# A change to a kernel

A Trainium2 kernel in raw Bass. Each change is traced through the code before it is run; then its result is given, and at the end why.

## The inputs

From the reference program:

~~~python
kernel_name = 'mk_hybrid_d1_jaxref_r8_b96e72'
~~~

The reference program's inputs, by name, type and shape:

~~~text
L0_attn_a_input_data: float32 [16, 256, 128]
L0_attn_a_qk: float32 [128, 128]
L0_attn_a_ov: float32 [128, 128]
L0_attn_b_ln1_g: float32 [128]
L0_attn_b_ln1_b: float32 [128]
L0_attn_b_w_in: float32 [128, 512]
L0_attn_b_w_conv: float32 [256, 4]
L0_attn_b_b_conv: float32 [256]
L0_attn_b_w_xproj: float32 [256, 96]
L0_attn_b_w_dt: float32 [64, 256]
L0_attn_b_b_dt: float32 [256]
L0_attn_b_A_log: float32 [256, 16]
L0_attn_b_Dp: float32 [256]
L0_attn_b_w_out: float32 [256, 128]
L0_attn_b_ln2_g: float32 [128]
L0_attn_b_ln2_b: float32 [128]
L0_attn_b_w_ff1: float32 [128, 512]
L0_attn_b_b_ff1: float32 [512]
L0_attn_b_w_ff2: float32 [512, 128]
L0_attn_b_b_ff2: float32 [128]
L0_ffn_Wg: float32 [128, 8]
L0_ffn_W1: float32 [8, 128, 256]
L0_ffn_W2: float32 [8, 256, 128]
~~~

## The kernel

This version passes the check below. Parts that the changes do not touch are left out, as marked.

~~~python
from contextlib import ExitStack
import concourse.bass as bass
from concourse import mybir
P = 128
ALU = mybir.AluOpType
ACT = mybir.ActivationFunctionType
AX = mybir.AxisListType.X
F32 = mybir.dt.float32
BF16 = mybir.dt.bfloat16
I32 = mybir.dt.int32
EPS = 1e-5
MASKED = -1e30
DIGITS = 15
class Chain:
    def __init__(self, eng, sem):
        self.eng, self.sem = eng, sem
        self.base, self.i, self.per, self.trips, self.k = 0, None, 0, 0, 0
    def loop(self, i, per, trips):
        self.base += self.k
        self.i, self.per, self.trips, self.k = i, per, trips, 0
    def end(self):
        assert self.k == self.per, (self.k, self.per)
        self.base += self.per * self.trips
        self.i, self.k = None, 0
    def step(self, ins):
        ins.then_inc(self.sem, 1)
        self.k += 1
    def wait(self):
        at = self.base + self.k
        self.eng.wait_ge(self.sem, at if self.i is None else self.i * self.per + at)
    def link(self, ins):
        self.step(ins)
        self.wait()
def hybrid_kernel(nc, x_in, qk, ov, ln1_g, ln1_b, w_in, w_conv, b_conv, w_xproj, w_dt, b_dt, A_log, Dp, w_out,
                  ln2_g, ln2_b, w_ff1, b_ff1, w_ff2, b_ff2, Wg, W1, W2, out, routed_in, routed_out):
    B, S, D = x_in.shape
    T = B * S
    NT = T // P
    E = Wg.shape[1]
    F = W1.shape[2]
    FC = F // P
    CAP = max(1, T // E)
    RT = (T + E * (P - 1)) // P
    DI, TAPS = w_conv.shape
    NB = DI // P
    N = A_log.shape[1]
    R = w_dt.shape[0]
    FF = w_ff1.shape[1]
    FFC = FF // P
    G = 512
    NG = T // G
    GT = G // P
    GB = G // S
    PAD = TAPS - 1
    SP_ = S + PAD
    BC3 = 3 * 2 * N
    assert NT * E == 256 and RT % 3 == 0 and BC3 == 96 and S == 2 * P
    with ExitStack() as ctx:
        def sb(name, shape, dt=F32):
            return ctx.enter_context(nc.sbuf_tensor(name, shape, dt))
        def sem(name):
            return ctx.enter_context(nc.semaphore(name))
        bank = [ctx.enter_context(nc.psum_tensor(f"bank{k}", [P, 512], F32)) for k in range(4)]
        decay_ps = ctx.enter_context(nc.psum_tensor("decay_ps", [P, 2, NB, G], F32))
        bank += [decay_ps[:, s, b, :] for s in range(2) for b in range(NB)]
        bank = [b[:, :] for b in bank]
        X = sb("X", [P, NT, D])
# ... lines 68 to 74 left out
        XN = r_zs[:, 0, :].rearrange("p (j d) -> p j d", j=NT)
        Y = r_zs[:, 1, :].rearrange("p (j d) -> p j d", j=NT)
        XA = r_delta[:, 0, :].rearrange("p (j d) -> p j d", j=NT)
        early = r_delta[:, 1, :]
        mask, qk_s, ov_s = early[:, 0:S], early[:, S:S + D], early[:, S + D:S + 2 * D]
# ... lines 80 to 83 left out
        work = sb("work", [P, max(6144, 2048 + B * SP_)])
        def carve(at, *shape):
            n = 1
            for k in shape:
                n *= k
            names = " ".join("abcd"[:len(shape)])
            v = work[:, at:at + n]
            if len(shape) > 1:
                v = v.rearrange(f"p ({names}) -> p {names}", **dict(zip("abcd", shape)))
            return v
        xn_a = carve(0, 2, 2, P)
        xT_a = carve(512, 2, S)
        uv_a = carve(1024, 2, 512)
        sc_a = carve(2048, 2, 384)
        pr_a = carve(2816, 2, 384)
        pT_a = carve(3584, 2, 384)
# ... lines 100 to 128 left out
        ident = sb("ident", [P, P])
# ... lines 130 to 148 left out
        stats = sb("stats", [P, NT, 6])
        mean2 = sb("mean2", [P, NT])
        var4 = sb("var4", [P, NT])
        vv = sb("vv", [P, NT])
        guess = sb("guess", [P, NT], I32)
        t32 = sb("t32", [P, NT])
        rs = sb("rs", [P, NT])
        nmr = sb("nmr", [P, NT])
        rs2 = sb("rs2", [P, NT])
        nmr2 = sb("nmr2", [P, NT])
        nmax = sb("nmax", [P, 2, 2])
        psum_e = sb("psum_e", [P, 2, 2])
        rinv = sb("rinv", [P, 2, 2])
# ... lines 162 to 180 left out
        ones_row = sb("ones_row", [1, P])
        pick = sb("pick", [BC3, 2 * N, P], BF16)
        bc_parts = sb("bc_parts", [BC3, T], BF16)
        s_const = sem("s_const")
        s_passed = sem("s_passed")
        s_zeros = sem("s_zeros")
        s_x = [sem(f"s_x{q}") for q in range(4)]
# ... lines 188 to 192 left out
        a_xn = sem("a_xn")
        a_xT_ps = sem("a_xT_ps")
        a_xT = sem("a_xT")
        a_uv_ps = sem("a_uv_ps")
        a_uv = sem("a_uv")
        a_sc_ps = sem("a_sc_ps")
        a_max = sem("a_max")
        a_exp = sem("a_exp")
        a_pT_ps = sem("a_pT_ps")
        a_pT = sem("a_pT")
        a_out_ps = sem("a_out_ps")
        s_weights_prep = sem("s_weights_prep")
        s_conv_ps = sem("s_conv_ps")
        class Turn:
            def __init__(self, tag):
                self.xs = sem(f"{tag}_xs")
                self.ps = sem(f"{tag}_ps")
                self.xT = sem(f"{tag}_xT")
# ... lines 211 to 240 left out
        m_z = sem("m_z")
# ... lines 242 to 271 left out
        def col(v, axis=1):
            return v.unsqueeze(axis)
        def over_tiles(v):
            return col(v, 2).broadcast_to([P, E, NT])
        def over_experts(v):
            return col(v, 1).broadcast_to([P, E, NT])
        def by_tile(v):
            return v.rearrange("p e j -> p j e")
        def tokens_of(g, n):
            return bass.ds(g * G + n // N * G, G)
        def rows(routed, i):
            return routed[bass.ds(i * (3 * P), 3 * P), :].rearrange("(k p) d -> p k d", p=P)
        def apart(eng, semaphore, value):
            eng.wait_ge(semaphore, value)
            eng.sem_inc(s_passed, 1)
        block = ctx.enter_context(nc.Block())
        N_WEIGHTS = 19
        @block.sync
        def _(sp):
            for q in range(4):
                a, b = q * NT // 4, (q + 1) * NT // 4
                sp.dma_start(X[:, a:b, :], x_tiles[:, a:b, :]).then_inc(s_x[q], 16)
            sp.dma_start(qk_s[:, :], qk).then_inc(s_attn_w, 16)
            sp.dma_start(ov_s[:, :], ov).then_inc(s_attn_w, 16)
            def experts(n):
                sp.dma_start(W1s, W1.rearrange("e d f -> d e f")).then_inc(s_experts[n], 16)
                for c in range(FC):
                    sp.dma_start(W2s[:, :, c, :], W2[:, c * P:(c + 1) * P, :].rearrange("e p d -> p e d")).then_inc(
                        s_experts[n], 16)
            experts(0)
            def ld(dst, src):
                sp.dma_start(dst, src).then_inc(s_weights, 16)
            with nc.allow_non_contiguous_dma(reason="small weights"):
                ld(Wg_s[:, :], Wg)
                for v, w in ((g1, ln1_g), (b1, ln1_b), (g2, ln2_g), (b2, ln2_b)):
                    ld(v[:, :], w.rearrange("(p a) -> p a", a=1))
                ld(win_s[:, :], w_in)
                ld(wconv_row[0:1, :, :], w_conv.rearrange("(a c) k -> a k c", a=1))
                ld(bconv_s[:, :], b_conv.rearrange("(b p) -> p b", p=P))
                ld(wx_s[:, :, :], w_xproj.rearrange("(b p) r -> p b r", p=P))
                ld(wdt_s[:, :], w_dt)
                ld(bdt_s[:, :], b_dt.rearrange("(b p) -> p b", p=P))
                ld(Aneg[:, :, :], A_log.rearrange("(b p) n -> p b n", p=P))
                ld(Dp_s[:, :], Dp.rearrange("(b p) -> p b", p=P))
                ld(wout_s[:, :, :], w_out.rearrange("(b p) d -> p b d", p=P))
                ld(wff1_s[:, :], w_ff1)
                ld(bff1_s[:, :], b_ff1.rearrange("(c p) -> p c", p=P))
                ld(wff2_s[:, :, :], w_ff2.rearrange("(c p) d -> p c d", p=P))
                ld(bff2_s[0:1, :], b_ff2.rearrange("(a d) -> a d", a=1))
            sp.wait_ge(s_zeros, 1)
            sp.dma_start(routed_in.rearrange("(k p) d -> p k d", p=P),
                         col(Y[:, 0, :]).broadcast_to([P, RT, D])).then_inc(s_routed_clear, 16)
            def routed_tiles(f):
                def store(i):
                    sp.wait_ge(f.y, i + 2)
                    sp.dma_start(rows(routed_out, i), ry).then_inc(f.stored, 16)
                sp.sem_inc(f.stored, 16)
                with sp.Fori(0, RT // 3) as i:
                    store(i)
            routed_tiles(ffn[0])
            sp.wait_ge(c_gated, NG + 1)
            experts(1)
            routed_tiles(ffn[1])
            for q in range(4):
                a, b = q * NT // 4, (q + 1) * NT // 4
                sp.wait_ge(ffn[1].added, q + 1)
                sp.dma_start(out_tiles[:, a:b, :], X[:, a:b, :]).then_inc(s_out, 16)
            sp.wait_ge(s_out, 64)
        @block.gpsimd
        def _(pool):
            ch = Chain(pool, g_chain)
            pool.memset(Y[:, 0, :], 0.0).then_inc(s_zeros, 1)
            ch.step(pool.memset(ident[:, :], 0.0))
            ch.step(pool.memset(below_b[:, :], 1.0))
            ch.step(pool.memset(mask[:, :], 0.0))
            ch.step(pool.memset(resets[:, :, :], 1.0))
            ch.step(pool.memset(pick[:, :, :], 0.0))
            ch.step(pool.memset(ones_b[:, :], 1.0))
# ... lines 350 to 354 left out
            ch.step(pool.iota(digits[:, :, :], [[0, 2], [1, 3]], base=1, channel_multiplier=0))
            ch.link(pool.iota(kk[:, :, :], [[1, RT], [0, E]], base=0, channel_multiplier=0,
                              allow_small_or_imprecise_dtypes=True))
            ch.step(pool.affine_select(out=ident[:, :], in_=ident[:, :], compare_op=ALU.not_equal, fill=1.0, base=0,
                                       pattern=[[-1, P]], channel_multiplier=1))
            ch.step(pool.affine_select(out=below_b[:, :], in_=below_b[:, :], compare_op=ALU.is_gt, fill=0.0, base=0,
                                       pattern=[[1, P]], channel_multiplier=-1))
            ch.step(pool.affine_select(out=mask[:, P:S], in_=mask[:, P:S], compare_op=ALU.is_ge, fill=MASKED, base=0,
                                       pattern=[[-1, P]], channel_multiplier=1))
            ch.step(pool.memset(resets[:, :, 0:1], 0.0))
            blocks = same_expert[:, :].rearrange("p (e j) -> p e j", j=NT)
            ch.step(pool.affine_select(out=blocks, in_=blocks, compare_op=ALU.is_ge, fill=0.0, base=0,
                                       pattern=[[-NT, P // NT], [0, NT]], channel_multiplier=1))
            ch.wait()
            ch.step(pool.affine_select(out=blocks, in_=blocks, compare_op=ALU.is_ge, fill=0.0, base=NT - 1,
                                       pattern=[[NT, P // NT], [0, NT]], channel_multiplier=-1))
# ... lines 371 to 405 left out
        def _(act):
            ch = Chain(act, a_chain)
            A = nc.scalar.activation
            act.wait_ge(s_const, 1)
            act.preload_act_table(ACT.Exp)
            with act.Fori(0, B // 2) as i:
                for s in range(2):
                    act.wait_ge(a_uv_ps, i * 2 + (s + 1))
                    A(uv_a[:, s], bank[2 + s], ACT.Copy).then_inc(a_uv, 1)
                for s in range(2):
                    act.wait_ge(a_max, i * 4 + (2 * s + 2))
                    A(pr_a[:, s, 0:P], sc_a[:, s, 0:P], ACT.Exp, scale=-1.0, bias=nmax[:, s, 0:1],
                      accum_out=psum_e[:, s, 0:1])
                    A(pr_a[:, s, P:P + S], sc_a[:, s, P:P + S], ACT.Exp, scale=-1.0, bias=nmax[:, s, 1:2],
                      accum_out=psum_e[:, s, 1:2]).then_inc(a_exp, 1)
            def route_ffn(f):
                act.sem_inc(f.copied, 2)
                act.sem_inc(f.logits, 2)
                with act.Fori(0, NG // 2) as i:
                    for s in range(2):
                        apart(act, f.turn.xs, i * 2 + (s + 1))
                        A(XN[:, bass.ds(i * (2 * GT) + s * GT, GT), :], xs[:, s], ACT.Copy).then_inc(f.copied, 1)
                    for s in range(2):
                        act.wait_ge(f.logits, i * 2 + (s + 1))
                        act.wait_ge(f.turn.ps, i * 2 + (s + 3))
                        A(xsT[:, s], bank[s], ACT.Copy).then_inc(f.turn.xT, 1)
                act.wait_ge(f.shifted, 1)
                A(pe, pe, ACT.Exp).then_inc(f.exps, 1)
                act.preload_act_table(ACT.Gelu)
                def load(i):
                    act.dma_start(xin, rows(routed_in, i)).then_inc(f.loaded, 16)
                def tiles(i):
                    for s in range(3):
                        act.wait_ge(f.h_ps, i * 3 + (s + 1))
                        A(rh[:, s], bank[s][:, 0:F], ACT.Gelu).then_inc(f.h, 1)
                act.wait_ge(f.scattered, 16 * NT)
                load(0)
                with act.Fori(0, RT // 3 - 1) as i:
                    act.wait_ge(f.x_ps, i + 1)
                    load(i + 1)
                    tiles(i)
                tiles(RT // 3 - 1)
# ... lines 448 to 491 left out
            with act.Fori(0, NG // 2) as i:
                for s in range(2):
                    if s == 0:
                        act.wait_ge(c_gated, NG + 1)
                    apart(act, p_xa, i * 2 + (s + 1))
                    A(ygs[:, s], xm[:, :, bass.ds(i * (2 * G) + s * G, G)], ACT.Copy).then_inc(p_yg, 1)
                    for q in range(GT):
                        j = i * (2 * GT) + (s * GT + q)
# ... lines 500 to 509 left out
        def _(dve):
            V = nc.vector
            ch = Chain(dve, v_chain)
            def rsqrt(w, r, at):
                g, t = guess[:, at], t32[:, at]
                ch.link(V.tensor_scalar(g, w.bitcast(I32), 1, None, ALU.logical_shift_right))
                ch.link(V.tensor_scalar(r.bitcast(I32), g, -1.0, float(0x5f3759df), ALU.mult, ALU.add))
                for _ in range(4):
                    ch.link(V.scalar_tensor_tensor(out=t, in0=r, scalar=-0.5, in1=r, op0=ALU.mult, op1=ALU.mult))
                    ch.link(V.tensor_tensor(t, t, w, ALU.mult))
                    ch.link(V.scalar_tensor_tensor(out=r, in0=t, scalar=1.5, in1=r, op0=ALU.add, op1=ALU.mult))
            def norm_factors(j0=0, j1=NT):
                st, at = stats[:, j0:j1, :], slice(j0, j1)
                ch.step(V.tensor_tensor(mean2[:, at], st[:, :, 1], st[:, :, 4], ALU.add))
                ch.step(V.tensor_tensor(var4[:, at], st[:, :, 1], st[:, :, 4], ALU.subtract))
                ch.link(V.tensor_tensor(t32[:, at], st[:, :, 2], st[:, :, 5], ALU.add))
                ch.link(V.tensor_tensor(var4[:, at], var4[:, at], var4[:, at], ALU.mult))
                ch.link(V.scalar_tensor_tensor(out=var4[:, at], in0=t32[:, at], scalar=4.0 / D, in1=var4[:, at],
                                               op0=ALU.mult, op1=ALU.add))
                ch.link(V.tensor_scalar(vv[:, at], var4[:, at], 0.25, EPS, ALU.mult, ALU.add))
                rsqrt(vv[:, at], rs[:, at], at)
                ch.link(V.scalar_tensor_tensor(out=nmr[:, at], in0=mean2[:, at], scalar=-0.5, in1=rs[:, at],
                                               op0=ALU.mult, op1=ALU.mult))
            def one(tile, j):
                return tile[:, bass.ds(j, 1), :].rearrange("p a d -> p (a d)")
            def tile_stats(tile, j):
                return V.bn_stats(one(stats, j), one(tile, j))
            def normed(dst, src, j, r, m):
                return V.tensor_scalar(dst, one(src, j), r[:, bass.ds(j, 1)], m[:, bass.ds(j, 1)], ALU.mult, ALU.add)
            for j in range(NT):
                if j % (NT // 4) == 0:
                    dve.wait_ge(s_x[j * 4 // NT], 16)
                ch.step(tile_stats(X, j))
            ch.wait()
            norm_factors()
            dve.wait_ge(s_const, 1)
            with dve.Fori(0, B // 2) as i:
                for s in range(2):
                    for k in range(2):
                        last = normed(xn_a[:, s, k, :], X, i * 4 + (2 * s + k), rs, nmr)
                    last.then_inc(a_xn, 1)
                for s in range(2):
                    dve.wait_ge(a_xT_ps, i * 2 + (s + 1))
                    V.tensor_copy(xT_a[:, s], bank[s][:, 0:S]).then_inc(a_xT, 1)
                for s in range(2):
                    apart(dve, a_sc_ps, i * 2 + (s + 1))
                    V.tensor_tensor_reduce(sc_a[:, s, 0:P], bank[4 + s][:, 0:P], mask[:, P:S], -1.0 / D ** 0.5,
                                           3e38, ALU.add, ALU.min, nmax[:, s, 0:1]).then_inc(a_max, 1)
                    V.tensor_tensor_reduce(sc_a[:, s, P:P + S], bank[4 + s][:, P:P + S], mask[:, :], -1.0 / D ** 0.5,
                                           3e38, ALU.add, ALU.min, nmax[:, s, 1:2]).then_inc(a_max, 1)
                for s in range(2):
                    dve.wait_ge(a_pT_ps, i * 2 + (s + 1))
                    V.tensor_copy(pT_a[:, s], bank[s][:, 0:384]).then_inc(a_pT, 1)
                ch.loop(i, 6 + 4, B // 2)
                for s in range(2):
                    dve.wait_ge(a_exp, i * 2 + (s + 1))
                    ch.link(V.reciprocal(rinv[:, s], psum_e[:, s]))
                    dve.wait_ge(a_out_ps, i * 2 + (s + 1))
                    for k in range(2):
                        xt = one(X, i * 4 + (2 * s + k))
                        ch.step(V.scalar_tensor_tensor(out=xt, in0=bank[2 + s][:, k * P:(k + 1) * P],
                                                       scalar=rinv[:, s, k:k + 1], in1=xt, op0=ALU.mult,
                                                       op1=ALU.add))
                ch.wait()
                dve.sem_inc(s_passed, 1)
                for k in range(4):
                    ch.step(tile_stats(X, i * 4 + k))
            ch.end()
            ch.wait()
            def route_ffn(f):
                norm_factors()
                with dve.Fori(0, NG // 2) as i:
                    for s in range(2):
# ... lines 583 to 589 left out
                ch.link(V.tensor_reduce(tl, by_tile(logits), AX, ALU.max))
                V.tensor_tensor(pe, logits, over_experts(tl), ALU.subtract).then_inc(f.shifted, 1)
                dve.wait_ge(f.exps, 1)
                ch.link(V.tensor_reduce(tl, by_tile(pe), AX, ALU.add))
# ... lines 594 to 633 left out
                def before(n, dst):
                    within = bank[0][:, 0:E * NT].rearrange("p (e j) -> p e j", e=E)
                    totals = bank[1][:, 0:E * NT]
                    dve.wait_ge(f.counts, n)
                    flat = incl.rearrange("p e j -> p (e j)")
                    ch.link(V.tensor_tensor_scan(flat, resets[:, :, :].rearrange("p e j -> p (e j)"), totals, 0.0,
                                                 ALU.mult, ALU.add))
                    ch.link(V.tensor_tensor(dst, incl, totals.rearrange("p (e j) -> p e j", e=E), ALU.subtract))
                    ch.link(V.tensor_tensor(dst, dst, within, ALU.add))
# ... lines 643 to 679 left out
                def turned_tiles(i):
                    dve.wait_ge(f.x_ps, i + 1)
                    V.tensor_copy(rxT, bank[6][:, 0:3 * P].rearrange("p (s t) -> p s t", s=3)).then_inc(f.x, 1)
                def tiles(i, more):
                    if more:
                        turned_tiles(i + 1)
                    for s in range(3):
                        dve.wait_ge(f.hT_ps, i * 3 + (s + 1))
                        V.tensor_copy(rhT[:, s], bank[3 + s][:, 0:F]).then_inc(f.hT, 1)
                    dve.wait_ge(f.stored, i * 16 + 16)
                    dve.wait_ge(f.y_ps, i + 1)
                    V.tensor_copy(ry, bank[7][:, 0:3 * P].rearrange("p (s d) -> p s d", s=3)).then_inc(f.y, 1)
# ... lines 692 to 695 left out
            def gathered_quarter(f, q):
                dve.wait_ge(f.gathered[q], 16 * NT // 4)
                for j in range(q * NT // 4, (q + 1) * NT // 4):
                    ch.step(V.scalar_tensor_tensor(out=X[:, j, :], in0=Y[:, j, :], scalar=gate[:, j:j + 1],
                                                   in1=X[:, j, :], op0=ALU.mult, op1=ALU.add))
                ch.wait()
            route_ffn(ffn[0])
            dve.wait_ge(s_weights, 16 * (N_WEIGHTS - 1))
# ... lines 704 to 708 left out
            for b in range(NB):
                for c in range(3):
                    V.tensor_copy(wbc3[:, b, c * 2 * N:(c + 1) * 2 * N], wx_s[:, b, R:R + 2 * N]).then_inc(
                        s_weights_prep, 1)
                V.tensor_scalar(diagD[:, b, :], ident[:, :], Dp_s[:, b:b + 1], None, ALU.mult).then_inc(
                    s_weights_prep, 1)
            ch.link(V.memset(xaT[:, :, 0:PAD], 0.0))
            def norm_of_norm(j0, j1):
                at = slice(j0, j1)
                ch.link(V.tensor_scalar(var4[:, at], var4[:, at], 0.25, None, ALU.mult))
                ch.link(V.tensor_tensor(var4[:, at], var4[:, at], rs[:, at], ALU.mult))
                ch.link(V.tensor_tensor(var4[:, at], var4[:, at], rs[:, at], ALU.mult))
                ch.link(V.tensor_scalar(vv[:, at], var4[:, at], 1.0, EPS, ALU.mult, ALU.add))
                rsqrt(vv[:, at], rs2[:, at], at)
                ch.link(V.tensor_tensor(rs2[:, at], rs2[:, at], rs[:, at], ALU.mult))
                ch.link(V.scalar_tensor_tensor(out=nmr2[:, at], in0=mean2[:, at], scalar=-0.5, in1=rs2[:, at],
                                               op0=ALU.mult, op1=ALU.mult))
            def normed_group(g):
                for q in range(GT):
                    last = normed(xs[:, 0, q, :], X, g * GT + q, rs2, nmr2)
                last.then_inc(m_turn.xs, 1)
                dve.wait_ge(m_turn.ps, g + 1)
                V.tensor_scalar(xaT[:, bass.ds(g * GB, GB), PAD:SP_], bank[0].rearrange("p (q t) -> p q t", q=GB),
                                g1[:, 0:1], b1[:, 0:1], ALU.mult, ALU.add).then_inc(m_turn.xT, 1)
            for q in range(4):
                gathered_quarter(ffn[0], q)
                j0, j1 = q * NT // 4, (q + 1) * NT // 4
                for j in range(j0, j1):
                    ch.step(tile_stats(X, j))
                ch.wait()
                norm_factors(j0, j1)
                norm_of_norm(j0, j1)
                for g in range(q * NG // 4, (q + 1) * NG // 4):
                    normed_group(g)
            with dve.Fori(0, NG // 2) as i:
# ... lines 744 to 766 left out
            def times_B(g, n):
                m = g * N + n
                dve.wait_ge(c_h, m + 1)
                dve.wait_ge(c_B, m + 1)
                V.tensor_tensor(dBu[n % 2], du[:, :, tokens_of(g, n)], col(bank[2]).broadcast_to([P, NB, G]),
                                ALU.mult).then_inc(c_dBu, 1)
            def scan(g, n):
                m = g * N + n
                dve.wait_ge(c_dBu, m + 2)
                dve.wait_ge(c_decay, m + 1)
                dve.wait_ge(c_y, m + 1)
                V.tensor_tensor_scan(h[:, n % 4].rearrange("p b t -> p (b t)"),
                                     decay_ps[:, n % 2].rearrange("p b t -> p (b t)"),
                                     dBu[n % 2].rearrange("p b t -> p (b t)"), 0.0, ALU.mult, ALU.add).then_inc(c_h, 1)
            def gated(g):
                dve.wait_ge(c_y, g * N + (N + 4))
                at = tokens_of(g, 0)
                for b in range(NB):
                    last = V.tensor_tensor(xm[:, b, at], bank[b], zs[:, b, at], ALU.mult)
                last.then_inc(c_gated, 1)
# ... lines 787 to 813 left out
            def normed_group(g):
                for q in range(GT):
                    last = normed(xs[:, 0, q, :], XA, g * GT + q, rs, nmr)
                last.then_inc(d_turn.xs, 1)
            def turned_group(g):
                dve.wait_ge(d_turn.ps, g + 1)
                V.tensor_scalar(xsT[:, 0], bank[0], g2[:, 0:1], b2[:, 0:1], ALU.mult, ALU.add).then_inc(
                    d_turn.xT, 1)
# ... lines 822 to 840 left out
            dense_out(NG - 1, False)
            ch.wait()
            route_ffn(ffn[1])
            for q in range(4):
                gathered_quarter(ffn[1], q)
                dve.sem_inc(ffn[1].added, 1)
        @block.tensor
        def _(pe_):
            mm, tr = nc.tensor.matmul, nc.tensor.transpose
            pe_.wait_ge(s_const, 1)
            pe_.wait_ge(s_attn_w, 32)
            with pe_.Fori(0, B // 2) as i:
                for s in range(2):
                    pe_.wait_ge(a_xn, i * 2 + (s + 1))
                    for k in range(2):
                        last = tr(bank[s][:, k * P:(k + 1) * P], xn_a[:, s, k, :], ident[:, :])
                    last.then_inc(a_xT_ps, 1)
                for s in range(2):
                    pe_.wait_ge(a_xT, i * 2 + (s + 1))
                    mm(bank[2 + s][:, 0:S], qk_s[:, :], xT_a[:, s], start=True, stop=True)
                    for k in range(2):
                        last = mm(bank[2 + s][:, S + k * P:S + (k + 1) * P], xT_a[:, s, k * P:(k + 1) * P],
                                  ov_s[:, :], start=True, stop=True)
                    last.then_inc(a_uv_ps, 1)
                for s in range(2):
                    pe_.wait_ge(a_uv, i * 2 + (s + 1))
                    mm(bank[4 + s][:, 0:P], uv_a[:, s, 0:P], xT_a[:, s, 0:P], start=True, stop=True)
                    mm(bank[4 + s][:, P:P + S], uv_a[:, s, P:S], xT_a[:, s, :], start=True,
                       stop=True).then_inc(a_sc_ps, 1)
                for s in range(2):
                    pe_.wait_ge(a_exp, i * 2 + (s + 1))
                    for k in range(3):
                        last = tr(bank[s][:, k * P:(k + 1) * P], pr_a[:, s, k * P:(k + 1) * P], ident[:, :])
                    last.then_inc(a_pT_ps, 1)
                for s in range(2):
                    pe_.wait_ge(a_pT, i * 2 + (s + 1))
                    v = [uv_a[:, s, S + k * P:S + (k + 1) * P] for k in range(2)]
                    mm(bank[2 + s][:, 0:P], pT_a[:, s, 0:P], v[0], start=True, stop=True)
                    mm(bank[2 + s][:, P:S], pT_a[:, s, P:2 * P], v[0], start=True, stop=False)
                    mm(bank[2 + s][:, P:S], pT_a[:, s, 2 * P:3 * P], v[1], start=False,
                       stop=True).then_inc(a_out_ps, 1)
            pe_.wait_ge(s_weights, 16 * (N_WEIGHTS - 1))
            def route_ffn(f, n):
                pe_.sem_inc(f.turn.ps, 2)
                with pe_.Fori(0, NG // 2) as i:
# ... lines 886 to 898 left out
                def turn(x):
                    for half in range(2):
                        last = tr(bank[4][:, half * P:(half + 1) * P], x[:, half * P:(half + 1) * P], ident[:, :])
                    last.then_inc(f.turned, 1)
# ... lines 903 to 920 left out
                def turned_tiles(i):
                    pe_.wait_ge(f.loaded, i * 16 + 16)
                    for s in range(3):
                        last = tr(bank[6][:, s * P:(s + 1) * P], xin[:, s, :], ident[:, :])
                    last.then_inc(f.x_ps, 1)
# ... lines 926 to 959 left out
            def turned_group(turn, g):
                pe_.wait_ge(turn.xs, g + 1)
                for q in range(GT):
                    last = tr(bank[0][:, q * P:(q + 1) * P], xs[:, 0, q, :], ident[:, :])
                last.then_inc(turn.ps, 1)
            pe_.sem_inc(m_xc, 1)
            pe_.sem_inc(m_z, 1)
            def in_proj(g, more):
                seqs = bass.ds(g * GB, GB)
                pe_.wait_ge(m_turn.xT, g + 1)
                pe_.wait_ge(m_xc, g + 1)
                for b in range(NB):
                    for k in range(TAPS):
                        last = mm(bank[2 + b], wfold[:, k, b * P:(b + 1) * P], xaT[:, seqs, k:k + S],
                                  start=(k == 0), stop=(k == TAPS - 1))
                last.then_inc(m_xc_ps, 1)
                if more:
                    turned_group(m_turn, g + 1)
                pe_.wait_ge(m_z, g + 1)
                for b in range(NB):
                    last = mm(bank[4 + b], win_s[:, DI + b * P:DI + (b + 1) * P], xaT[:, seqs, PAD:SP_],
                              start=True, stop=True)
                last.then_inc(m_z_ps, 1)
            turned_group(m_turn, 0)
            with pe_.Fori(0, NG - 1) as g:
                in_proj(g, True)
            in_proj(NG - 1, False)
            pe_.wait_ge(m_xc, NG + 1)
            pe_.wait_ge(m_z, NG + 1)
            pe_.sem_inc(m_bc, 2)
            pe_.sem_inc(m_raw, 2)
            with pe_.Fori(0, NG // 2) as i:
                def to_dt(s):
                    at = bass.ds(i * (2 * G) + s * G, G)
                    for b in range(NB):
                        last = mm(bank[s][0:R, :], wx_s[:, b, 0:R], xm[:, b, at], start=(b == 0), stop=(b == NB - 1))
                    last.then_inc(m_dt_ps, 1)
                def to_bc(s):
                    at = bass.ds(i * (2 * G) + s * G, G)
                    pe_.wait_ge(m_bc, i * 2 + (s + 1))
                    for b in range(NB):
                        last = mm(bank[2 + s][0:BC3, :], wbc3[:, b, :], xm[:, b, at], start=(b == 0),
                                  stop=(b == NB - 1))
                    last.then_inc(m_bc_ps, 1)
                def to_raw(s):
                    pe_.wait_ge(m_dt, i * 2 + (s + 1))
                    pe_.wait_ge(m_raw, i * 2 + (s + 1))
                    for b in range(NB):
                        last = mm(bank[4 + 2 * s + b], wdt_s[:, b * P:(b + 1) * P], dtT[0:R, s], start=True,
                                  stop=True)
                    last.then_inc(m_raw_ps, 1)
# ... lines 1011 to 1018 left out
            def pick_B(g, n):
                pe_.wait_ge(c_dBu, g * N + (n + 1))
                mm(bank[2], pick[:, n % N, :], bc_parts[:, tokens_of(g, n)], start=True, stop=True).then_inc(c_B, 1)
            def pick_C(g, n):
                if n > 0:
                    pe_.wait_ge(c_C_sb, g * N + n)
                mm(bank[3], pick[:, N + n % N, :], bc_parts[:, tokens_of(g, n)], start=True, stop=True).then_inc(
                    c_C, 1)
            def sum_state(g, n):
                if n == 0:
                    pe_.wait_ge(c_gated, g + 1)
                    for b in range(NB):
                        mm(bank[b], diagD[:, b, :], xm[:, b, tokens_of(g, 0)], start=True, stop=False)
                pe_.wait_ge(c_hC, g * N + (n + 3))
                for b in range(NB):
                    last = mm(bank[b], ident[:, :], h[:, n % 4, b, :], start=False, stop=(n == N - 1))
                last.then_inc(c_y, 1)
# ... lines 1036 to 1083 left out
_INS = ["L0_attn_a_input_data", "L0_attn_a_qk", "L0_attn_a_ov", "L0_attn_b_ln1_g", "L0_attn_b_ln1_b",
# ... lines 1085 to 1088 left out
def kernel(**inputs):
# ... lines 1090 to 1095 left out
    for name in _INS:
        a = _np.ascontiguousarray(inputs[name])
        arrays[f"in_{name}"] = a
        args.append(nc.dram_tensor(f"in_{name}", a.shape, _mybir.dt.from_np(a.dtype), kind="ExternalInput").ap())
# ... lines 1100 to 1102 left out
    args.append(nc.dram_tensor("out_0", shape, _mybir.dt.float32, kind="ExternalOutput").ap())
    for name in ("routed_in", "routed_out"):
        args.append(nc.dram_tensor(name, (rows, shape[2]), _mybir.dt.float32, kind="Internal").ap())
# ... lines 1106 to 1109 left out
~~~

## The check

Each version is built for the chip and then run in the instruction-level simulator with its race detector on. The run must end, and the outputs must be finite and agree with the reference within bounds. A version can fail by a data race, a semaphore race, a deadlock, NaN or inf, wrong values, a read of memory that it has not written, or a refusal by the build. The simulator fills memory that was never written with NaN and refuses most reads of bytes that still belong to an earlier tile. The race detector takes semaphore waits and drains, with what follows from them, as order. Queue order serves between TensorE's matmuls and transposes, except in the row-tile case below; on another engine it does not order a compute instruction's write after an earlier compute instruction's read, whatever the distance. It also counts as data races, when nothing orders them, two engines on one PSUM bank and 32-partition quadrant, reads included; two matmuls from different row tiles of one tiling mode into one bank and quadrant; and two Pool instructions in which different Q7 cores both read or both write the same 16 partitions, the cores being counted from each operand's start partition. A wait on an engine's compute instruction covers its earlier compute instructions. Most reads of SBUF or PSUM bytes last written under another tensor's name are refused, padding included.

## Change 1, to the kernel above

~~~diff
--- before.py
+++ after.py
@@ -149,13 +149,11 @@
         stats = sb("stats", [P, NT, 6])
         mean2 = sb("mean2", [P, NT])
         var4 = sb("var4", [P, NT])
-        vv = sb("vv", [P, NT])
-        guess = sb("guess", [P, NT], I32)
-        t32 = sb("t32", [P, NT])
-        rs = sb("rs", [P, NT])
-        nmr = sb("nmr", [P, NT])
-        rs2 = sb("rs2", [P, NT])
-        nmr2 = sb("nmr2", [P, NT])
+        vv = sb("vv", [P, 2, NT])
+        t32 = sb("t32", [P, 2, NT])
+        factor = sb("factor", [P, 2, NT])
+        offset = sb("offset", [P, 2, NT])
+        rs, nmr, rs2, nmr2 = factor[:, 0], offset[:, 0], factor[:, 1], offset[:, 1]
         nmax = sb("nmax", [P, 2, 2])
         psum_e = sb("psum_e", [P, 2, 2])
         rinv = sb("rinv", [P, 2, 2])
@@ -181,6 +179,7 @@
         ones_row = sb("ones_row", [1, P])
         pick = sb("pick", [BC3, 2 * N, P], BF16)
         bc_parts = sb("bc_parts", [BC3, T], BF16)
+        s_first_const = sem("s_first_const")
         s_const = sem("s_const")
         s_passed = sem("s_passed")
         s_zeros = sem("s_zeros")
@@ -201,6 +200,7 @@
         a_pT_ps = sem("a_pT_ps")
         a_pT = sem("a_pT")
         a_out_ps = sem("a_out_ps")
+        a_fin = sem("a_fin")
         s_weights_prep = sem("s_weights_prep")
         s_conv_ps = sem("s_conv_ps")
         class Turn:
@@ -286,6 +286,8 @@
             eng.sem_inc(s_passed, 1)
         block = ctx.enter_context(nc.Block())
         N_WEIGHTS = 19
+        FIRST = 1
+        ATT_LOOP = (B - 4) // 2
         @block.sync
         def _(sp):
             for q in range(4):
@@ -342,8 +344,13 @@
             ch = Chain(pool, g_chain)
             pool.memset(Y[:, 0, :], 0.0).then_inc(s_zeros, 1)
             ch.step(pool.memset(ident[:, :], 0.0))
+            ch.link(pool.memset(mask[:, :], 0.0))
+            ch.step(pool.affine_select(out=ident[:, :], in_=ident[:, :], compare_op=ALU.not_equal, fill=1.0, base=0,
+                                       pattern=[[-1, P]], channel_multiplier=1))
+            ch.link(pool.affine_select(out=mask[:, P:S], in_=mask[:, P:S], compare_op=ALU.is_ge, fill=MASKED, base=0,
+                                       pattern=[[-1, P]], channel_multiplier=1))
+            pool.sem_inc(s_first_const, 1)
             ch.step(pool.memset(below_b[:, :], 1.0))
-            ch.step(pool.memset(mask[:, :], 0.0))
             ch.step(pool.memset(resets[:, :, :], 1.0))
             ch.step(pool.memset(pick[:, :, :], 0.0))
             ch.step(pool.memset(ones_b[:, :], 1.0))
@@ -355,12 +362,8 @@
             ch.step(pool.iota(digits[:, :, :], [[0, 2], [1, 3]], base=1, channel_multiplier=0))
             ch.link(pool.iota(kk[:, :, :], [[1, RT], [0, E]], base=0, channel_multiplier=0,
                               allow_small_or_imprecise_dtypes=True))
-            ch.step(pool.affine_select(out=ident[:, :], in_=ident[:, :], compare_op=ALU.not_equal, fill=1.0, base=0,
-                                       pattern=[[-1, P]], channel_multiplier=1))
             ch.step(pool.affine_select(out=below_b[:, :], in_=below_b[:, :], compare_op=ALU.is_gt, fill=0.0, base=0,
                                        pattern=[[1, P]], channel_multiplier=-1))
-            ch.step(pool.affine_select(out=mask[:, P:S], in_=mask[:, P:S], compare_op=ALU.is_ge, fill=MASKED, base=0,
-                                       pattern=[[-1, P]], channel_multiplier=1))
             ch.step(pool.memset(resets[:, :, 0:1], 0.0))
             blocks = same_expert[:, :].rearrange("p (e j) -> p e j", j=NT)
             ch.step(pool.affine_select(out=blocks, in_=blocks, compare_op=ALU.is_ge, fill=0.0, base=0,
@@ -406,18 +409,27 @@
         def _(act):
             ch = Chain(act, a_chain)
             A = nc.scalar.activation
-            act.wait_ge(s_const, 1)
             act.preload_act_table(ACT.Exp)
-            with act.Fori(0, B // 2) as i:
-                for s in range(2):
-                    act.wait_ge(a_uv_ps, i * 2 + (s + 1))
-                    A(uv_a[:, s], bank[2 + s], ACT.Copy).then_inc(a_uv, 1)
-                for s in range(2):
-                    act.wait_ge(a_max, i * 4 + (2 * s + 2))
+            def attend(n, c=0):
+                s = (n + c) % 2 if isinstance(n, int) else c % 2
+                def has(k):
+                    return not isinstance(n, int) or 0 <= n + c + k < B
+                if has(0):
+                    act.wait_ge(a_max, (n * 2) + (2 * c + 2))
                     A(pr_a[:, s, 0:P], sc_a[:, s, 0:P], ACT.Exp, scale=-1.0, bias=nmax[:, s, 0:1],
                       accum_out=psum_e[:, s, 0:1])
                     A(pr_a[:, s, P:P + S], sc_a[:, s, P:P + S], ACT.Exp, scale=-1.0, bias=nmax[:, s, 1:2],
                       accum_out=psum_e[:, s, 1:2]).then_inc(a_exp, 1)
+                if has(1):
+                    act.wait_ge(a_uv_ps, n + (c + 2))
+                    A(uv_a[:, 1 - s], bank[3 - s], ACT.Copy).then_inc(a_uv, 1)
+            for n in range(-1, FIRST):
+                attend(n)
+            with act.Fori(0, ATT_LOOP) as i:
+                for c in range(2):
+                    attend(i * 2, FIRST + c)
+            for n in range(FIRST + 2 * ATT_LOOP, B):
+                attend(n)
             def route_ffn(f):
                 act.sem_inc(f.copied, 2)
                 act.sem_inc(f.logits, 2)
@@ -510,26 +522,27 @@
         def _(dve):
             V = nc.vector
             ch = Chain(dve, v_chain)
-            def rsqrt(w, r, at):
-                g, t = guess[:, at], t32[:, at]
-                ch.link(V.tensor_scalar(g, w.bitcast(I32), 1, None, ALU.logical_shift_right))
-                ch.link(V.tensor_scalar(r.bitcast(I32), g, -1.0, float(0x5f3759df), ALU.mult, ALU.add))
-                for _ in range(4):
+            def norm_factors(j0=0, j1=NT, twice=False):
+                st, k = stats[:, j0:j1, :], 2 if twice else 1
+                mean, var = mean2[:, j0:j1], var4[:, j0:j1]
+                v, t, r, o = (x[:, 0:k, j0:j1] for x in (vv, t32, factor, offset))
+                ch.step(V.tensor_tensor(mean, st[:, :, 1], st[:, :, 4], ALU.add))
+                ch.step(V.tensor_tensor(var, st[:, :, 1], st[:, :, 4], ALU.subtract))
+                ch.link(V.tensor_tensor(t[:, 0], st[:, :, 2], st[:, :, 5], ALU.add))
+                ch.link(V.tensor_tensor(var, var, var, ALU.mult))
+                ch.link(V.scalar_tensor_tensor(out=var, in0=t[:, 0], scalar=4.0 / D, in1=var, op0=ALU.mult,
+                                               op1=ALU.add))
+                if twice:
+                    ch.step(V.tensor_scalar(v[:, 1], var, 0.25 * (1 + EPS), EPS * EPS, ALU.mult, ALU.add))
+                ch.link(V.tensor_scalar(v[:, 0], var, 0.25, EPS, ALU.mult, ALU.add))
+                ch.link(V.tensor_scalar(r.bitcast(I32), v.bitcast(I32), 1, None, ALU.logical_shift_right))
+                ch.link(V.tensor_scalar(r.bitcast(I32), r.bitcast(I32), -1.0, float(0x5f3759df), ALU.mult, ALU.add))
+                for _ in range(3):
                     ch.link(V.scalar_tensor_tensor(out=t, in0=r, scalar=-0.5, in1=r, op0=ALU.mult, op1=ALU.mult))
-                    ch.link(V.tensor_tensor(t, t, w, ALU.mult))
+                    ch.link(V.tensor_tensor(t, t, v, ALU.mult))
                     ch.link(V.scalar_tensor_tensor(out=r, in0=t, scalar=1.5, in1=r, op0=ALU.add, op1=ALU.mult))
-            def norm_factors(j0=0, j1=NT):
-                st, at = stats[:, j0:j1, :], slice(j0, j1)
-                ch.step(V.tensor_tensor(mean2[:, at], st[:, :, 1], st[:, :, 4], ALU.add))
-                ch.step(V.tensor_tensor(var4[:, at], st[:, :, 1], st[:, :, 4], ALU.subtract))
-                ch.link(V.tensor_tensor(t32[:, at], st[:, :, 2], st[:, :, 5], ALU.add))
-                ch.link(V.tensor_tensor(var4[:, at], var4[:, at], var4[:, at], ALU.mult))
-                ch.link(V.scalar_tensor_tensor(out=var4[:, at], in0=t32[:, at], scalar=4.0 / D, in1=var4[:, at],
-                                               op0=ALU.mult, op1=ALU.add))
-                ch.link(V.tensor_scalar(vv[:, at], var4[:, at], 0.25, EPS, ALU.mult, ALU.add))
-                rsqrt(vv[:, at], rs[:, at], at)
-                ch.link(V.scalar_tensor_tensor(out=nmr[:, at], in0=mean2[:, at], scalar=-0.5, in1=rs[:, at],
-                                               op0=ALU.mult, op1=ALU.mult))
+                ch.link(V.scalar_tensor_tensor(out=o, in0=col(mean).broadcast_to([P, k, j1 - j0]), scalar=-0.5,
+                                               in1=r, op0=ALU.mult, op1=ALU.mult))
             def one(tile, j):
                 return tile[:, bass.ds(j, 1), :].rearrange("p a d -> p (a d)")
             def tile_stats(tile, j):
@@ -542,40 +555,53 @@
                 ch.step(tile_stats(X, j))
             ch.wait()
             norm_factors()
-            dve.wait_ge(s_const, 1)
-            with dve.Fori(0, B // 2) as i:
-                for s in range(2):
-                    for k in range(2):
-                        last = normed(xn_a[:, s, k, :], X, i * 4 + (2 * s + k), rs, nmr)
-                    last.then_inc(a_xn, 1)
-                for s in range(2):
-                    dve.wait_ge(a_xT_ps, i * 2 + (s + 1))
-                    V.tensor_copy(xT_a[:, s], bank[s][:, 0:S]).then_inc(a_xT, 1)
-                for s in range(2):
-                    apart(dve, a_sc_ps, i * 2 + (s + 1))
+            dve.wait_ge(s_first_const, 1)
+            def attend(n, c=0):
+                s = (n + c) % 2 if isinstance(n, int) else c % 2
+                r = 1 - s
+                def has(k):
+                    return not isinstance(n, int) or 0 <= n + c + k < B
+                if has(-1):
+                    dve.wait_ge(a_pT_ps, n + c)
+                    V.tensor_copy(pT_a[:, r], bank[6 + r][:, 0:384]).then_inc(a_pT, 1)
+                if has(0):
+                    apart(dve, a_sc_ps, n + (c + 1))
                     V.tensor_tensor_reduce(sc_a[:, s, 0:P], bank[4 + s][:, 0:P], mask[:, P:S], -1.0 / D ** 0.5,
                                            3e38, ALU.add, ALU.min, nmax[:, s, 0:1]).then_inc(a_max, 1)
                     V.tensor_tensor_reduce(sc_a[:, s, P:P + S], bank[4 + s][:, P:P + S], mask[:, :], -1.0 / D ** 0.5,
                                            3e38, ALU.add, ALU.min, nmax[:, s, 1:2]).then_inc(a_max, 1)
-                for s in range(2):
-                    dve.wait_ge(a_pT_ps, i * 2 + (s + 1))
-                    V.tensor_copy(pT_a[:, s], bank[s][:, 0:384]).then_inc(a_pT, 1)
-                ch.loop(i, 6 + 4, B // 2)
-                for s in range(2):
-                    dve.wait_ge(a_exp, i * 2 + (s + 1))
-                    ch.link(V.reciprocal(rinv[:, s], psum_e[:, s]))
-                    dve.wait_ge(a_out_ps, i * 2 + (s + 1))
+                if has(2):
+                    dve.wait_ge(a_xT_ps, n + (c + 3))
+                    V.tensor_copy(xT_a[:, s], bank[s][:, 0:S]).then_inc(a_xT, 1)
+                if has(3):
                     for k in range(2):
-                        xt = one(X, i * 4 + (2 * s + k))
-                        ch.step(V.scalar_tensor_tensor(out=xt, in0=bank[2 + s][:, k * P:(k + 1) * P],
-                                                       scalar=rinv[:, s, k:k + 1], in1=xt, op0=ALU.mult,
-                                                       op1=ALU.add))
-                ch.wait()
-                dve.sem_inc(s_passed, 1)
-                for k in range(4):
-                    ch.step(tile_stats(X, i * 4 + k))
+                        last = normed(xn_a[:, r, k, :], X, n * 2 + (2 * (c + 3) + k), rs, nmr)
+                    last.then_inc(a_xn, 1)
+                if has(-1):
+                    dve.wait_ge(a_exp, n + c)
+                    ch.link(V.reciprocal(rinv[:, r], psum_e[:, r]))
+                    dve.wait_ge(a_out_ps, n + c)
+                    for k in range(2):
+                        xt = one(X, n * 2 + (2 * (c - 1) + k))
+                        last = V.scalar_tensor_tensor(out=xt, in0=bank[4 + r][:, k * P:(k + 1) * P],
+                                                      scalar=rinv[:, r, k:k + 1], in1=xt, op0=ALU.mult, op1=ALU.add)
+                        if k == 0:
+                            ch.step(last)
+                    last.then_inc(a_fin, 1)
+                    apart(dve, a_fin, n + (c + 2))
+                    for k in range(2):
+                        ch.step(tile_stats(X, n * 2 + (2 * (c - 1) + k)))
+            for n in range(-3, FIRST):
+                attend(n)
+            with dve.Fori(0, ATT_LOOP) as i:
+                ch.loop(i, 2 * 4, ATT_LOOP)
+                for c in range(2):
+                    attend(i * 2, FIRST + c)
             ch.end()
+            for n in range(FIRST + 2 * ATT_LOOP, B + 1):
+                attend(n)
             ch.wait()
+            dve.wait_ge(s_const, 1)
             def route_ffn(f):
                 norm_factors()
                 with dve.Fori(0, NG // 2) as i:
@@ -713,16 +739,6 @@
                 V.tensor_scalar(diagD[:, b, :], ident[:, :], Dp_s[:, b:b + 1], None, ALU.mult).then_inc(
                     s_weights_prep, 1)
             ch.link(V.memset(xaT[:, :, 0:PAD], 0.0))
-            def norm_of_norm(j0, j1):
-                at = slice(j0, j1)
-                ch.link(V.tensor_scalar(var4[:, at], var4[:, at], 0.25, None, ALU.mult))
-                ch.link(V.tensor_tensor(var4[:, at], var4[:, at], rs[:, at], ALU.mult))
-                ch.link(V.tensor_tensor(var4[:, at], var4[:, at], rs[:, at], ALU.mult))
-                ch.link(V.tensor_scalar(vv[:, at], var4[:, at], 1.0, EPS, ALU.mult, ALU.add))
-                rsqrt(vv[:, at], rs2[:, at], at)
-                ch.link(V.tensor_tensor(rs2[:, at], rs2[:, at], rs[:, at], ALU.mult))
-                ch.link(V.scalar_tensor_tensor(out=nmr2[:, at], in0=mean2[:, at], scalar=-0.5, in1=rs2[:, at],
-                                               op0=ALU.mult, op1=ALU.mult))
             def normed_group(g):
                 for q in range(GT):
                     last = normed(xs[:, 0, q, :], X, g * GT + q, rs2, nmr2)
@@ -736,8 +752,7 @@
                 for j in range(j0, j1):
                     ch.step(tile_stats(X, j))
                 ch.wait()
-                norm_factors(j0, j1)
-                norm_of_norm(j0, j1)
+                norm_factors(j0, j1, twice=True)
                 for g in range(q * NG // 4, (q + 1) * NG // 4):
                     normed_group(g)
             with dve.Fori(0, NG // 2) as i:
@@ -847,38 +862,52 @@
         @block.tensor
         def _(pe_):
             mm, tr = nc.tensor.matmul, nc.tensor.transpose
-            pe_.wait_ge(s_const, 1)
+            pe_.wait_ge(s_first_const, 1)
             pe_.wait_ge(s_attn_w, 32)
-            with pe_.Fori(0, B // 2) as i:
-                for s in range(2):
-                    pe_.wait_ge(a_xn, i * 2 + (s + 1))
+            pe_.sem_inc(a_fin, 2)
+            def attend(n, c=0):
+                s = (n + c) % 2 if isinstance(n, int) else c % 2
+                r = 1 - s
+                def has(k):
+                    return not isinstance(n, int) or 0 <= n + c + k < B
+                if has(-1):
+                    pe_.wait_ge(a_exp, n + c)
+                    for k in range(3):
+                        last = tr(bank[6 + r][:, k * P:(k + 1) * P], pr_a[:, r, k * P:(k + 1) * P], ident[:, :])
+                    last.then_inc(a_pT_ps, 1)
+                if has(2):
+                    pe_.wait_ge(a_xn, n + (c + 3))
                     for k in range(2):
                         last = tr(bank[s][:, k * P:(k + 1) * P], xn_a[:, s, k, :], ident[:, :])
                     last.then_inc(a_xT_ps, 1)
-                for s in range(2):
-                    pe_.wait_ge(a_xT, i * 2 + (s + 1))
-                    mm(bank[2 + s][:, 0:S], qk_s[:, :], xT_a[:, s], start=True, stop=True)
-                    for k in range(2):
-                        last = mm(bank[2 + s][:, S + k * P:S + (k + 1) * P], xT_a[:, s, k * P:(k + 1) * P],
-                                  ov_s[:, :], start=True, stop=True)
-                    last.then_inc(a_uv_ps, 1)
-                for s in range(2):
-                    pe_.wait_ge(a_uv, i * 2 + (s + 1))
+                if has(0):
+                    pe_.wait_ge(a_uv, n + (c + 1))
+                    pe_.wait_ge(a_fin, n + (c + 1))
                     mm(bank[4 + s][:, 0:P], uv_a[:, s, 0:P], xT_a[:, s, 0:P], start=True, stop=True)
                     mm(bank[4 + s][:, P:P + S], uv_a[:, s, P:S], xT_a[:, s, :], start=True,
                        stop=True).then_inc(a_sc_ps, 1)
-                for s in range(2):
-                    pe_.wait_ge(a_exp, i * 2 + (s + 1))
-                    for k in range(3):
-                        last = tr(bank[s][:, k * P:(k + 1) * P], pr_a[:, s, k * P:(k + 1) * P], ident[:, :])
-                    last.then_inc(a_pT_ps, 1)
-                for s in range(2):
-                    pe_.wait_ge(a_pT, i * 2 + (s + 1))
-                    v = [uv_a[:, s, S + k * P:S + (k + 1) * P] for k in range(2)]
-                    mm(bank[2 + s][:, 0:P], pT_a[:, s, 0:P], v[0], start=True, stop=True)
-                    mm(bank[2 + s][:, P:S], pT_a[:, s, P:2 * P], v[0], start=True, stop=False)
-                    mm(bank[2 + s][:, P:S], pT_a[:, s, 2 * P:3 * P], v[1], start=False,
+                if has(-1):
+                    pe_.wait_ge(a_pT, n + c)
+                    v = [uv_a[:, r, S + k * P:S + (k + 1) * P] for k in range(2)]
+                    mm(bank[4 + r][:, 0:P], pT_a[:, r, 0:P], v[0], start=True, stop=True)
+                    mm(bank[4 + r][:, P:S], pT_a[:, r, P:2 * P], v[0], start=True, stop=False)
+                    mm(bank[4 + r][:, P:S], pT_a[:, r, 2 * P:3 * P], v[1], start=False,
                        stop=True).then_inc(a_out_ps, 1)
+                if has(1):
+                    pe_.wait_ge(a_xT, n + (c + 2))
+                    mm(bank[2 + r][:, 0:S], qk_s[:, :], xT_a[:, r], start=True, stop=True)
+                    for k in range(2):
+                        last = mm(bank[2 + r][:, S + k * P:S + (k + 1) * P], xT_a[:, r, k * P:(k + 1) * P],
+                                  ov_s[:, :], start=True, stop=True)
+                    last.then_inc(a_uv_ps, 1)
+            for n in range(-2, FIRST):
+                attend(n)
+            with pe_.Fori(0, ATT_LOOP) as i:
+                for c in range(2):
+                    attend(i * 2, FIRST + c)
+            for n in range(FIRST + 2 * ATT_LOOP, B + 1):
+                attend(n)
+            pe_.wait_ge(s_const, 1)
             pe_.wait_ge(s_weights, 16 * (N_WEIGHTS - 1))
             def route_ffn(f, n):
                 pe_.sem_inc(f.turn.ps, 2)
@@ -985,7 +1014,6 @@
                 in_proj(g, True)
             in_proj(NG - 1, False)
             pe_.wait_ge(m_xc, NG + 1)
-            pe_.wait_ge(m_z, NG + 1)
             pe_.sem_inc(m_bc, 2)
             pe_.sem_inc(m_raw, 2)
             with pe_.Fori(0, NG // 2) as i:
@@ -1002,6 +1030,7 @@
                                   stop=(b == NB - 1))
                     last.then_inc(m_bc_ps, 1)
                 def to_raw(s):
+                    pe_.wait_ge(m_z, NG + 1)
                     pe_.wait_ge(m_dt, i * 2 + (s + 1))
                     pe_.wait_ge(m_raw, i * 2 + (s + 1))
                     for b in range(NB):
~~~

### Trace

1. Hunks in diff order.
 - Buffers: `vv`, `t32` become [P, 2, NT]; `factor`, `offset` replace `rs`, `nmr`, `rs2`, `nmr2`; `guess` goes.
 - Semaphores `s_first_const`, `a_fin`; constants `FIRST`, `ATT_LOOP`.
 - Pool: `ident` and `mask` are built first, then `s_first_const` is raised.
 - ACT, DVE, PE attention: pair loops become a skewed pipeline `attend(n, c)`; transposed probabilities move to banks 6/7, outputs to banks 4/5; `s_const` waits move or go.
 - `norm_factors(twice)` absorbs `rsqrt` and `norm_of_norm`, with 3 Newton rounds.
 - PE: the `m_z` wait moves into `to_raw`.

2. Sizes. `NT * E == 256`, `S == 2 * P` and `RT % 3 == 0` fit E=8, NT=32, B=16 (RT=39), used as the example. `ATT_LOOP` = 6, so the loop covers sequences 1..12 and the epilogue starts at 13. In the loop `has` is always true: largest is 12+3 = 15 < 16, smallest 1-1 = 0. Slot `c % 2` equals (n+c)%2 because n = 2i. Counts match.

3. Pool. Both memsets precede `ch.link(pool.memset(mask...))`, whose wait covers both; both selects precede the second link; then `pool.sem_inc(s_first_const, 1)`. `below_b` is still selected after the `kk` link. Attention reads only `ident` and `mask` of the constants. Do PE and DVE get the others later? Both execute `wait_ge(s_const, 1)` before `route_ffn`. ACT lost its wait, but its first routing work is `apart(act, f.turn.xs, ...)`, raised by DVE after `s_const`. Whether a temporary constant lies in an attention buffer is in left-out allocations.

4. First trips. DVE n=-3: `normed` of sequence 0 into `xn_a[0]`, `a_xn`=1. PE n=-2: waits 1, transposes to bank 0, `a_xT_ps`=1. DVE n=-2: copies to `xT_a[0]`, then normalises sequence 1. PE n=-1: transposes sequence 1, then waits `a_xT`≥1 and writes bank 2 (r=0). ACT n=-1: `a_uv_ps`≥1, copies `bank[3 - s]` with s=1, bank 2, to `uv_a[0]`. PE n=0: `a_xn`≥3 (DVE n=-1), `a_uv`≥1, `a_fin`≥1. Every producer stands earlier.

5. Could a middle trip n deadlock? PE starts on `a_exp`≥n (ACT n-1), then `a_xn`≥n+3 (DVE n-1), `a_uv`≥n+1 (ACT n-1), `a_fin`≥n+1 (sequence n-2, DVE n-1), `a_pT`≥n (first act of DVE n, needing only PE's first transposes), `a_xT`≥n+2 (DVE n-1). DVE n needs `a_sc_ps`≥n+1, `a_xT_ps`≥n+3 and `a_out_ps`≥n, all PE n and all reachable. ACT n needs `a_max`≥2n+2 and `a_uv_ps`≥n+2. No cycle. The last trip n=16 has only `has(-1)` on PE and DVE, and ACT stops at 15 with `a_exp`=16, as needed.

6. PSUM reuse.
 - Bank 4+s: scores n overwrite output n-2. `a_fin` starts at 2 and gains one per sequence, so ≥n+1 means sequences 0..n-2 are finished. Output n-1 overwrites scores n-1: PE's `a_exp`≥n follows `a_max`, hence DVE's reads.
 - Bank 2+r: sequence n+1 overwrites n-1; `a_uv`≥n+1 was waited in the same trip.
 - Banks 0/1: `a_xT`≥n+1 was waited in trip n-1.
 - Banks 6/7: `a_pT` of trip n-1 is ahead of need.
 - Accumulation: the two opening matmuls use `start=True` on disjoint columns. The Trainium skill's PSUM page says `first_mm` clears the bank's bits, not data; column group 0:P is already complete, and only P:S accumulates afterwards. Closed.

7. SBUF reuse.
 - `xn_a[r]` n+3 against PE's read of n+1: DVE has `a_xT_ps`≥n+3.
 - `xT_a[s]` n+2 against score reads of n: `apart(dve, a_sc_ps, n + (c + 1))` stands before it.
 - `uv_a` n+1 against output reads of n-1: `a_uv_ps` is raised after that output matmul, and matmuls complete in order (the Trainium skill, TensorE page).
 - `sc_a`, `nmax` n against ACT's n-2: DVE waited `a_exp`≥n-1 in trip n-1.
 - `pr_a`, `psum_e` n against readers of n-2: `a_max` for n follows DVE's `a_pT_ps`≥n and the earlier reciprocal.
 - `pT_a` n-1: `a_out_ps`≥n-1 from the previous trip.
 - `rinv`: its readers of n-3 were waited through `a_fin`.

8. DVE against itself. The second output write raises only `a_fin`; do the stats read X early? `apart(dve, a_fin, n + (c + 2))`: for sequence 0 the wait is 3 = 2+1, so that write is done, and the wait covers the first write. `normed` of sequence n+3 reads X four trips before X is rewritten; PE's `a_xn` and DVE's `a_xT_ps` waits join them. Chain count per trip: reciprocal, first output, two stats = 4; two trips give 8, as `ch.loop(i, 2 * 4, ATT_LOOP)` says. The prologue has no chain steps, and `ch.end()` precedes the epilogue.

9. Could `a_fin`, raised by two engines, be a semaphore race? DVE's first increment follows `a_out_ps`, which PE raises after its `sem_inc(a_fin, 2)`. PE's waits for 1 and 2 are thus met by its own increment in order; later ones need every increment up to the value. Closed.

10. `norm_factors`. `v[:, 1]` is a step, then `v[:, 0]` a link, so both rows are ready. With k=1 only row 0 is touched; no unwritten row 1 is read. The shift writes `r` as int32 and the next op converts it in place over the same elements. `col(mean).broadcast_to([P, k, ...])` gives matching shapes.
 Algebra: (var+EPS)(var/(var+EPS)+EPS) = var(1+EPS)+EPS², which is `0.25 * (1 + EPS), EPS * EPS` on `var4`. So `factor[:, 1]` is the former product, and the offset carries the same -0.5. Newton errors run about 3e-2, 2e-3, 5e-6, then rounding: three rounds suffice. Left-out callers of `guess` or `rsqrt` cannot be judged.

11. `m_z`. Banks 4 and 5 hold z; the first later writer shown is `to_raw`, bank 4+2s+b, and it now waits `m_z`≥NG+1 itself. `to_dt` uses banks 0/1 and `to_bc` banks 2/3, behind `m_turn.xT` and `m_xc`≥NG+1. `to_dt` also reads `xm`, whose writer is left out; `m_xc` is the remaining wait for it.

12. Hand-over to routing. DVE's last `a_out_ps`≥16 and `a_fin` mean PE and ACT have finished with the shared work buffers before DVE writes there. Growth is one NT row, 128 bytes per partition here.

13. No printed line gives a fault. The riskiest access is scores n over output n-2 in bank 4+s, closed by `pe_.wait_ge(a_fin, n + (c + 1))`. What remains is the unseen writer of `xm` and unseen aliases. The forecast is a pass.

Verdict before the run: it passes the check (chance of passing: 86 in 100).

### Result

The version passed the check.

## Why change 1 passed

A near version failed with a data race:

~~~text
RaceCondition: Single-core race (core 0)
READ(work) without proper synchronization with prior op WRITE(work) which is DVE instruction #59, but this READ is only synchronized with DVE instructions through #58.
Prior Instruction I-1467 : DVE TensorCopy wait:S[a_xT_ps]>=3 out=[dt.float32@work_set+512:[[6192, 128], [1, 256]]] in=[dt.float32@bank0_set:[[512, 128], [1, 256]]]  update:S[a_xT]++1
Current Instruction I-3885 :  PE Matmult wait:S[a_fin]>=1 out=[dt.float32@decay_ps_set:[[2048, 128], [1, 128]]] in=[dt.float32@work_set+512:[[6192, 128], [1, 128]], dt.float32@work_set+1024:[[6192, 128], [1, 128]]] start_tensor_calc=True stop_tensor_calc=True tile_size=(128, 128) tile_position=(0, 0) 
~~~

From that version to this one:

~~~diff
--- before.py
+++ after.py
@@ -565,7 +565,4 @@
                     dve.wait_ge(a_pT_ps, n + c)
                     V.tensor_copy(pT_a[:, r], bank[6 + r][:, 0:384]).then_inc(a_pT, 1)
-                if has(2):
-                    dve.wait_ge(a_xT_ps, n + (c + 3))
-                    V.tensor_copy(xT_a[:, s], bank[s][:, 0:S]).then_inc(a_xT, 1)
                 if has(0):
                     apart(dve, a_sc_ps, n + (c + 1))
@@ -574,4 +571,7 @@
                     V.tensor_tensor_reduce(sc_a[:, s, P:P + S], bank[4 + s][:, P:P + S], mask[:, :], -1.0 / D ** 0.5,
                                            3e38, ALU.add, ALU.min, nmax[:, s, 1:2]).then_inc(a_max, 1)
+                if has(2):
+                    dve.wait_ge(a_xT_ps, n + (c + 3))
+                    V.tensor_copy(xT_a[:, s], bank[s][:, 0:S]).then_inc(a_xT, 1)
                 if has(3):
                     for k in range(2):
~~~

The place where the near version broke is `xT_a`, which has two slots. In DVE trip n, `V.tensor_copy(xT_a[:, s], bank[s][:, 0:S])` puts sequence n+2 into the slot that the scores of sequence n still read. PE's trip n issues the transposes of n+2, which raise `a_xT_ps`, before those score matmuls. So `dve.wait_ge(a_xT_ps, n + (c + 3))` says nothing of the scores.

The line that closes this is `apart(dve, a_sc_ps, n + (c + 1))`, which now stands before the copy. `a_sc_ps` is raised by the second score matmul, and the checker's rule that a wait on an engine's compute instruction covers its earlier compute instructions takes in the first. The scores wait on `a_uv` and `a_fin`, behind the trip's earlier waits on `a_exp` and `a_xn`; none of these needs this copy, so no cycle arises.

The near version had the copy first. Its message names the pair: I-1467, waiting `a_xT_ps`>=3 (n=0, sequence 2), writes work+512, which is `xT_a[0]`. I-3885, waiting `a_fin`>=1, is sequence 0's first score matmul and reads the first 128 of those 256 columns, with `uv_a[0]` at work+1024. The differing hunks only move the copy. The deciding rule comes from the code and the check: a slot's rewrite must be ordered after its last reader. On a chip (not run) that order could overwrite sequence 0's data.

The trace in hindsight. The forecast was right. Step 7 decided it: it sets `xT_a[s]` n+2 against the score reads of n and closes it with `apart(dve, a_sc_ps, n + (c + 1))`, the order that the near version lacked. Step 13 ranked bank 4+s as riskiest; that access is also closed, by `a_fin`.

Step 3 (`f.turn.xs` "raised by DVE"), step 10 (callers of `guess` or `rsqrt`), step 11 (writer of `xm`) and step 12 (later users of the work buffer) touch left-out lines. For this check the pass settles the doubts over temporary constants, leftover callers, `xm` and aliases; it shows nothing about a chip.

To carry over. When a two-slot loop is skewed into a pipeline, check that each refill of a slot is ordered after the slot's last reader; a wait on the semaphore that says the new data is ready is enough only where it also covers that reader.
